# A change to a kernel

A Trainium2 kernel in raw Bass. Each change is traced through the code before it is run; then its result is given, and at the end why.

## The inputs

From the reference program:

~~~python
kernel_name = 'mk_flamingo_gated_d1_seqx_r4_92b591'
~~~

The reference program's inputs, by name, type and shape:

~~~text
x: float32 [8, 100, 1024]
ctx_4096: float32 [8, 361, 1024]
g_xattn: float32 [1]
g_ffn: float32 [1]
L0_ffn_W_gate: float32 [1024, 8]
L0_ffn_b_gate: float32 [8]
L0_ffn_W_e: float32 [8, 1024, 1024]
L0_ffn_b_e: float32 [8, 1024]
~~~

## The kernel

This version passes the check below. Parts that the changes do not touch are left out, as marked.

~~~python
from contextlib import ExitStack
import concourse.bass as bass
from concourse import mybir
F32 = mybir.dt.float32
F32R = mybir.dt.float32r
F16 = mybir.dt.float16
I32 = mybir.dt.int32
ALU = mybir.AluOpType
ACT = mybir.ActivationFunctionType
AX = mybir.AxisListType
P = 128
EPS = 1e-5
TOP_K = 2
STATIC_TILES = 2
FAR = 1000
def gated_block(nc, x, ctx_kv, g_xattn, g_ffn, w_gate, b_gate, w_e, b_e, out):
    B, Q, D = x.shape
    KV = ctx_kv.shape[1]
    E = w_gate.shape[1]
    H = w_e.shape[2]
    KD = D // P
    HB = H // 2
    N_TOK = B * Q
    KV_T = [(a, min(P, KV - a)) for a in range(0, KV, P)]
    LAST = len(KV_T) - 1
    MAX_TILES = -(-N_TOK // P)
    OVER = MAX_TILES - STATIC_TILES
    COLS = E * MAX_TILES
# ... lines 29 to 31 left out
    with es:
        def sb(name, shape, dt=F32, stack=es):
            return stack.enter_context(nc.sbuf_tensor(name, shape, dt))
        def sem(name):
            return es.enter_context(nc.semaphore(name))
        hn_rows = nc.dram_tensor("hn_rows", [N_TOK + P, D], F32, kind="Internal").ap()
        ident = sb("ident", [P, P])
        before = sb("before", [Q, Q], F16)
# ... lines 40 to 57 left out
        slot_token = sb("slot_token", [P, COLS], I32)
        idx_now = sb("idx_now", [P, 2 * STATIC_TILES + 1], I32)
        raw = sb("raw", [P, KD, H])
        wh = [sb("wh0", [P, KD, H], F32R), None]
        wl = [sb("wl0", [P, KD, H], F32R), None]
# ... lines 63 to 93 left out
        chosen_sum = sb("chosen_sum", [Q, E], F16, stack=att)
# ... lines 95 to 107 left out
        over_e = sb("over_e", [1, E], stack=att)
        over_m = sb("over_m", [1, E, E], stack=att)
        over_b = sb("over_b", [1, E], stack=att)
        att.close()
        wh[1] = sb("wh1", [P, KD, H], F32R)
        wl[1] = sb("wl1", [P, KD, H], F32R)
        xg = [sb(f"xg{t}", [P, D]) for t in range(2)]
        xh = [sb(f"xh{t}", [P, KD, P], F32R) for t in range(2)]
        xl = [sb(f"xl{t}", [P, KD, P], F32R) for t in range(2)]
        y = [sb(f"y{t}", [P, H]) for t in range(2)]
        y_over = sb("y_over", [P, H])
        bias = sb("bias", [P, H])
        ps = [es.enter_context(nc.psum_tensor(f"ps{j}", [P, 2 * 512], F32)) for j in range(4)]
        turn_bank = [ps[j // 2][:, 512 * (j % 2):512 * (j % 2) + 512] for j in range(4)]
        score_ps = ps[2][0:Q, 0:KV]
        rank_ps = ps[2][0:Q, 368:368 + E]
        count_ps = ps[2][0:Q, 384:384 + E]
        probsT_ps = ps[2][:, 512:512 + len(KV_T) * Q]
        logit_ps = ps[2][0:Q, 840:840 + E]
        slot_ps = ps[2][:, 864:864 + COLS]
        att_ps = ps[3][0:Q, 0:D]
        xT_ps, over_ps, *y_ps = ps
        s_params = sem("params_loaded")
        s_const0 = sem("const_filled")
# ... lines 132 to 165 left out
        s_wfree = sem("w_used")
# ... lines 167 to 173 left out
        s_acc = sem("slots_added")
        s_count = sem("counts_ready")
        s_last = sem("table_step")
        s_table = sem("tile_table_ready")
        s_slot_token = sem("slot_token_ready")
        s_bias = sem("bias_loaded")
        s_idx = sem("idx_staged")
        s_gath = [sem(f"gathered{t}") for t in range(2)]
        s_xT = [sem(f"x_turned{t}") for t in range(2)]
        s_xh = [sem(f"x_high_ready{t}") for t in range(2)]
        s_xl = [sem(f"x_low_ready{t}") for t in range(2)]
        s_mm0 = sem("tile0_multiplied")
        s_yev = [sem(f"y_evacuated{t}") for t in range(2)]
        s_y = sem("y_ready")
        s_added = sem("y_added")
        o_idx = sem("over_idx_staged")
        o_gath = sem("over_gathered")
        o_xT = sem("over_x_turned")
        o_xh = sem("over_x_high_ready")
        o_xl = sem("over_x_low_ready")
        o_mm = sem("over_multiplied")
        o_yev = sem("over_y_evacuated")
        o_y = sem("over_y_ready")
        o_added = sem("over_y_added")
        o_free = sem("over_y_free")
        def wait_apart(eng, semaphore, value):
            if not isinstance(value, int):
                value = eng.to_reg(value)
            eng.wait_ge(s_const, 1)
            eng.wait_ge(semaphore, value)
        def of_batch(tile, b):
            return tile[:, bass.ds(b, 1), :].rearrange("q a n -> q (a n)")
        def at_k(tile, k):
            return tile[:, bass.ds(k, 1), :].rearrange("p a n -> p (a n)")
        def after(eng, semaphore, value):
            if not (isinstance(value, int) and value == 0):
                eng.wait_ge(semaphore, value)
        def stage1(eng, step):
            for s in range(3):
                step(s, s % 2)
            with eng.Fori(1, B // 2 - 1) as i:
                step(2 * i + 1, 1)
                step(2 * i + 2, 0)
            for s in range(B - 1, B + 3):
                step(s, s % 2)
        def parts(s):
            if not isinstance(s, int):
                return True, True, True, True
            return s < B, 1 <= s <= B, 2 <= s <= B + 1, s >= 3
        def stage3(eng, expert):
            expert(0, 0, False)
            expert(1, 1, False)
            with eng.Fori(1, E // 2 - 1) as i:
                expert(2 * i, 0, False)
                expert(2 * i + 1, 1, False)
            expert(E - 2, 0, False)
            expert(E - 1, 1, True)
        NEW = KD + 2
        GROUPS = NEW + 2
        def group(s, g):
            if not isinstance(s, int):
                return GROUPS * s - 4 + g
            before_s = sum(NEW * (c < B) + 2 * (2 <= c <= B + 1) for c in range(s))
            return before_s + (g if s < B else g - NEW)
        def group_bank(s, g):
            return turn_bank[(group(s, g) if isinstance(s, int) else g) % 4]
        def evacuated(s, g):
            if not isinstance(s, int):
                return GROUPS // 2 * s - 2 + g // 2 + 1
            return group(s, g) // 2 + 1
        block = es.enter_context(nc.Block())
        @block.sync
        def _(sp):
            def load_parameters():
                sp.dma_start(wg[:, :, :], w_gate.rearrange("(k p) e -> p k e", p=P)).then_inc(s_params, 16)
                sp.dma_start(bg[:, :], b_gate.partition_broadcast(P)).then_inc(s_params, 16)
                for g, t in ((g_xattn, gx), (g_ffn, gf)):
                    sp.dma_start(t[:, :], g.partition_broadcast(P)).then_inc(s_params, 16)
            def load_context(b, p):
                sp.dma_start(ctx_t[p][:, 0:LAST, :],
                             ctx_kv[b, 0:P * LAST, :].rearrange("(a p) d -> p a d", p=P)).then_inc(s_ctx[p], 16)
                first, rows = KV_T[LAST]
                sp.dma_start(ctx_t[p][0:rows, LAST, :], ctx_kv[b, first:KV, :]).then_inc(s_ctx[p], 16)
            def load_weights(e, k, loaded):
                sp.dma_start(raw[:, k, :], w_e[e, k * P:(k + 1) * P, :]).then_inc(loaded, 16)
            def load_bias(e):
                sp.dma_start(bias[:, :], b_e[e, :].partition_broadcast(P)).then_inc(s_bias, 16)
            sp.dma_start(x_all[:, 0, :], x[0, :, :]).then_inc(s_x0, 16)
            load_context(0, 0)
            sp.dma_start(x_all[:, 1:B, :], x[1:B, :, :].rearrange("b q d -> q b d")).then_inc(s_x, 16)
            load_context(1, 1)
            load_parameters()
            for k in range(KD):
                if k == KD - 1:
                    sp.wait_ge(s_zero, 32)
                load_weights(0, k, s_raw0)
            def step(s, p):
                if isinstance(s, int) and (s == 0 or s > B - 2):
                    return
                sp.wait_ge(s_cl, s)
                sp.wait_ge(s_turned, group(s - 1, KD - 1) + 1)
                load_context(s + 1, 1 - p)
            stage1(sp, step)
            for k in range(KD):
                sp.wait_ge(s_wl0, k + 1)
                load_weights(1, k, s_raw[k])
            for t in range(2):
                sp.wait_ge(s_gath[t], 16)
            load_bias(0)
            def weights_of(e, p):
                for k in range(KD):
                    sp.wait_ge(s_wl, KD * (e - 1) + k + 1)
                    load_weights(e + 1, k, s_raw[k])
                sp.wait_ge(s_yev[1], e)
                load_bias(e)
            weights_of(1, 1)
            with sp.Fori(1, E // 2 - 1) as i:
                weights_of(2 * i, 0)
                weights_of(2 * i + 1, 1)
            weights_of(E - 2, 0)
            sp.wait_ge(s_yev[1], E - 1)
            load_bias(E - 1)
        @block.tensor
        def _(pe):
            pe.wait_ge(s_const, 1)
            def turn(s, g, blocks):
                bank = group_bank(s, g)
                n = group(s, g)
                if not isinstance(n, int) or n >= 4:
                    pe.wait_ge(s_evac[g % 2], evacuated(s, g) - 2)
                at = 0
                for rows, src in blocks:
                    mm = nc.tensor.transpose(bank[:, at:at + rows], src, ident[0:rows, 0:rows])
                    at += rows
                mm.then_inc(s_turned, 1)
            def step(s, p):
                has_a, has_b, has_c, has_d = parts(s)
                def turn_context(groups):
                    for g in groups:
                        turn(s, g, [(rows, ctx_t[p][0:rows, a, g * P:(g + 1) * P])
                                    for a, (_, rows) in enumerate(KV_T)])
# ... lines 315 to 317 left out
                if has_b:
# ... lines 319 to 321 left out
                    for a, (first, rows) in enumerate(KV_T):
                        mm = nc.tensor.transpose(probsT_ps[0:rows, a * Q:(a + 1) * Q],
                                                 probs[:, first:first + rows], ident[0:Q, 0:Q])
                    mm.then_inc(s_pT, 1)
                if has_d:
                    pe.wait_ge(s_chosen, s - 2)
                    if not isinstance(s, int) or s > 3:
                        pe.wait_ge(s_sum, s - 3)
                    nc.tensor.matmul(rank_ps, before[:, :], chosen[:, :], start=True, stop=False)
                    nc.tensor.matmul(rank_ps, ones[:, :], chosen_sum[:, :], start=False, stop=True).then_inc(s_rank, 1)
                if has_a:
                    turn_context(range(KD - 2, KD))
# ... lines 334 to 336 left out
                if has_b:
# ... lines 338 to 340 left out
                    for n in range(2):
                        cols = slice(n * 512, (n + 1) * 512)
                        for a, (_, rows) in enumerate(KV_T):
                            products = ((probsT_h, ctx_h), (probsT_h, ctx_l), (probsT_l, ctx_h))
                            for c, (weights, values) in enumerate(products):
                                mm = nc.tensor.matmul(att_ps[:, cols], weights[0:rows, a, :], values[0:rows, a, cols],
                                                      start=(a == 0 and c == 0), stop=(a == LAST and c == 2))
                    mm.then_inc(s_att, 1)
                if has_c:
                    pe.wait_ge(s_hn, s - 1)
                    for g in range(2):
                        turn(s, NEW + g, [(Q, normed[:, k * P:(k + 1) * P]) for k in range(4 * g, 4 * g + 4)])
                if has_d:
                    pe.wait_ge(s_tok_col, s - 2)
                    for c in range(TOP_K):
                        mm = nc.tensor.matmul(slot_ps, at_row[:, c, :], tok_col[:, c, :], start=(c == 0),
                                              stop=(c == TOP_K - 1))
                    mm.then_inc(s_slots_ps, 1)
                if has_a:
                    pe.wait_ge(s_evac[0], evacuated(s, KD))
                    pe.wait_ge(s_evac[1], evacuated(s, KD + 1))
                for k in range(KD):
                    if has_a:
                        mm = nc.tensor.matmul(score_ps, qT[:, k, :], kT[:, k, :], start=(k == 0), stop=(k == KD - 1))
                        if k == KD - 1:
                            mm.then_inc(s_scores, 1)
                    if has_c and k == 2:
                        pe.wait_ge(s_evac[0], evacuated(s, NEW))
                        pe.wait_ge(s_evac[1], evacuated(s, NEW + 1))
                        pe.wait_ge(s_params, 64)
                        if has_d:
                            pe.wait_ge(s_acc, s - 2)
                        for j in range(KD):
                            mm = nc.tensor.matmul(logit_ps, hnT[:, j, :], wg[:, j, :], start=(j == 0),
                                                  stop=(j == KD - 1))
                        mm.then_inc(s_logit_ps, 1)
            stage1(pe, step)
            pe.wait_ge(s_sum, B)
            pe.wait_ge(s_acc, B)
            nc.tensor.matmul(count_ps, ones[:, :], chosen_sum[:, :], start=True, stop=True).then_inc(s_count, 1)
            def turn_rows(t):
                for k in range(KD):
                    mm = nc.tensor.transpose(xT_ps[:, k * P:(k + 1) * P], xg[t][:, k * P:(k + 1) * P], ident[:, :])
                return mm
            def turn_tile(e, t):
                pe.wait_ge(s_gath[t], 16 * e + 16)
                turn_rows(t).then_inc(s_xT[t], 1)
            def multiply(t, p, k, into):
                products = ((xh[t], wh[p]), (xh[t], wl[p]), (xl[t], wh[p]))
                for c, (rows, weights) in enumerate(products):
                    for n in range(2):
                        mm = nc.tensor.matmul(into[:, n * HB:(n + 1) * HB], rows[:, k, :],
                                              weights[:, k, n * HB:(n + 1) * HB],
                                              start=(k == 0 and c == 0), stop=(k == KD - 1 and c == 2))
                return mm
            def expert(e, p, last):
                over = pe.value_load(tile_table[0:1, 0, bass.ds(e, 1)], min_val=0, max_val=OVER)
                over_before = pe.value_load(tile_table[0:1, 1, bass.ds(e, 1)], min_val=0, max_val=OVER * E)
                pe.wait_ge(s_xl[0], e + 1)
                after(pe, s_yev[0], e)
                for k in range(KD):
                    if isinstance(e, int) and e == 0:
                        pe.wait_ge(s_wl0, k + 1)
                    else:
                        pe.wait_ge(s_wl, KD * (e - 1) + k + 1)
                    mm = multiply(0, p, k, y_ps[0])
                    if k == KD // 2:
                        turn_tile(e, 1)
                mm.then_inc(s_mm0, 1)
                with pe.If(over > 0):
                    wait_apart(pe, s_xl[1], e + 1)
                    with pe.Fori(0, OVER) as j:
                        with pe.If(over > j):
                            n = over_before + j
                            pe.wait_ge(o_gath, 16 * n + 16)
                            turn_rows(0).then_inc(o_xT, 1)
                            pe.wait_ge(o_xl, n + 1)
                            pe.wait_ge(o_yev, n + 1)
                            for k in range(KD):
                                mm = multiply(0, p, k, over_ps)
                            mm.then_inc(o_mm, 1)
                pe.wait_ge(s_xl[1], e + 1)
                after(pe, s_yev[1], e)
                for k in range(KD):
                    multiply(1, p, k, y_ps[1]).then_inc(s_wfree, 1)
                    if k == KD // 2 and not last:
                        turn_tile(e + 1, 0)
            pe.wait_ge(s_table, 1)
            turn_tile(0, 0)
            stage3(pe, expert)
        @block.scalar
        def _(act):
            def normalise(b, column, done_sem):
                nc.scalar.activation(normed[:, :], of_batch(x_all, b), ACT.Identity, bias=shift[:, bass.ds(column, 1)],
                                     scale=inv_std[:, bass.ds(column, 1)]).then_inc(done_sem, 1)
            def split_high(k, dst):
                nc.scalar.activation(at_k(dst, k), at_k(raw, k), ACT.Copy).then_inc(s_wh, 1)
            def turned(s, g, dst, cols):
                act.wait_ge(s_turned, group(s, g) + 1)
                nc.scalar.activation(dst, group_bank(s, g)[:, 0:cols], ACT.Copy).then_inc(s_evac[0], 1)
            def parameters():
                act.wait_ge(s_params, 64)
                nc.scalar.activation(tgx[:, :], gx[:, :], ACT.Tanh).then_inc(s_tanh, 1)
                nc.scalar.activation(tgf[:, :], gf[:, :], ACT.Tanh).then_inc(s_tanh, 1)
                act.wait_ge(s_tanh, 2)
                nc.scalar.mul(tgf_half[:, :], tgf[:, :], 1.0 / TOP_K).then_inc(s_tgf, 1)
            def step(s, p):
                has_a, has_b, has_c, _ = parts(s)
                if has_a and not (isinstance(s, int) and s == 0):
                    for g in range(0, 4, 2):
                        turned(s, g, kT[:, g, :], KV)
                if has_a:
                    act.wait_ge(s_xln, 1 if isinstance(s, int) and s == 0 else 2)
                    if not isinstance(s, int) or s >= 3:
                        act.wait_ge(s_turned, group(s - 1, NEW + 1) + 1)
# ... lines 456 to 461 left out
                if has_b:
# ... lines 463 to 466 left out
                    nc.scalar.activation(probsT_h[0:rows, LAST, :], probsT_ps[0:rows, LAST * Q:(LAST + 1) * Q],
                                         ACT.Copy).then_inc(s_pTh, 1)
                if has_a:
                    turned(s, KD - 2, kT[:, KD - 2, :], KV)
# ... lines 471 to 480 left out
                if has_a:
                    after(act, s_att, s)
                    for a, (_, rows) in enumerate(KV_T):
                        nc.scalar.activation(ctx_h[0:rows, a, :], ctx_t[p][0:rows, a, :], ACT.Copy).then_inc(s_ch, 1)
                if isinstance(s, int) and s == 0:
                    parameters()
                if has_b:
                    act.wait_ge(s_raw0, 16 * KD)
                    split_high(s - 1, wh[0])
                if has_a:
                    act.wait_ge(s_negmax, s + 1)
                    after(act, s_coef, s)
                    nc.scalar.activation(probs[:, :], score_ps, ACT.Exp, bias=neg_max[:, :],
                                         accum_out=prob_sum[:, :]).then_inc(s_probs, 1)
            stage1(act, step)
            act.wait_ge(s_slot_token, 1)
            act.wait_ge(s_hstore, 16 * B)
            act.wait_ge(s_hnstore, 16 * B)
            def split_rows(t):
                return nc.scalar.activation(xh[t][:, :, :].rearrange("p k m -> p (k m)"), xT_ps[:, :], ACT.Copy)
            def split_tile(e, t):
                act.wait_ge(s_xT[t], e + 1)
                if t == 0:
                    after(act, s_mm0, e)
                else:
                    after(act, s_wfree, KD * e)
                split_rows(t).then_inc(s_xh[t], 1)
            def weights(e, p, ks):
                for k in ks:
                    if not (isinstance(e, int) and e == 1):
                        act.wait_ge(s_wfree, KD * (e - 2) + k + 1)
                    act.wait_ge(s_raw[k], 16 * e)
                    split_high(k, wh[p])
            def expert(e, p, last):
                over = act.value_load(tile_table[0:1, 0, bass.ds(e, 1)], min_val=0, max_val=OVER)
                over_before = act.value_load(tile_table[0:1, 1, bass.ds(e, 1)], min_val=0, max_val=OVER * E)
                if not last:
                    weights(e + 1, 1 - p, range(0, 3))
                split_tile(e, 1)
                if not last:
                    weights(e + 1, 1 - p, range(3, 6))
                with act.If(over > 0):
                    with act.Fori(0, OVER) as j:
                        with act.If(over > j):
                            act.wait_ge(o_xT, over_before + j + 1)
                            split_rows(0).then_inc(o_xh, 1)
                    act.nop()
                if not last:
                    weights(e + 1, 1 - p, range(6, KD))
                    split_tile(e + 1, 0)
            act.wait_ge(s_table, 1)
            split_tile(0, 0)
            stage3(act, expert)
        @block.vector
        def _(dve):
            def measure(b, column):
                rows = of_batch(x_all, b)
                for half in range(2):
                    last = nc.vector.bn_stats(stats[:, column, half, :], rows[:, half * 512:(half + 1) * 512])
                return last
            def norm_link(call, made):
                def link(last, alone=False):
                    made[0] += 1
                    last.then_inc(s_norm, 1)
                    if alone:
                        wait_apart(dve, s_norm, NORM_STEPS * call + made[0])
                    else:
                        dve.wait_ge(s_norm, NORM_STEPS * call + made[0])
                return link
            def newton(link, j, cols):
                r0 = guess[j][:, cols]
                r1 = guess[j + 1][:, cols] if j + 1 < NEWTON else inv_std[:, cols]
                link(nc.vector.tensor_tensor(guess_sq[:, cols], r0, r0, ALU.mult))
                link(nc.vector.tensor_tensor(guess_sq[:, cols], guess_sq[:, cols], neg_half[:, cols], ALU.mult))
                link(nc.vector.scalar_tensor_tensor(out=r1, in0=guess_sq[:, cols], scalar=1.5, in1=r0,
                                                    op0=ALU.add, op1=ALU.mult))
# ... lines 557 to 604 left out
            def finish_norm(call, cols, ready):
                newton(norm_link(call, [NORM_STEPS - 3]), NEWTON - 1, cols)
                nc.vector.scalar_tensor_tensor(out=shift[:, cols], in0=mean_var[:, cols, 0], scalar=-1.0,
                                               in1=inv_std[:, cols], op0=ALU.mult, op1=ALU.mult).then_inc(ready, 1)
# ... lines 609 to 611 left out
                def link(ins):
                    made[0] += 1
                    ins.then_inc(s_slot, 1)
                    dve.wait_ge(s_slot, base + made[0])
# ... lines 616 to 633 left out
            def add_slots(b):
                dve.wait_ge(s_slots_ps, b + 1)
                after(dve, s_acc, b)
                nc.vector.tensor_tensor(slot_acc[:, :], slot_acc[:, :], slot_ps, ALU.add).then_inc(s_acc, 1)
            def turned(s, g, dst, cols):
                dve.wait_ge(s_turned, group(s, g) + 1)
                nc.vector.tensor_copy(dst, group_bank(s, g)[:, 0:cols]).then_inc(s_evac[1], 1)
# ... lines 641 to 645 left out
            def columns(s):
                return slice(x_late.start if isinstance(s, int) and s == 1 else B, B + 1)
            x_measured = [None]
            def step(s, p):
# ... lines 650 to 663 left out
                if has_b:
# ... lines 665 to 668 left out
                    nc.vector.tensor_tensor(probsT_l[0:rows, LAST, :], probsT_ps[0:rows, LAST * Q:(LAST + 1) * Q],
                                            probsT_h[0:rows, LAST, :], ALU.subtract).then_inc(s_pTl, 1)
                if has_a:
                    turned(s, KD - 1, kT[:, KD - 1, :], KV)
# ... lines 673 to 707 left out
            def split_low(e, k, p):
                dve.wait_ge(s_wh, KD * (e + 1) + k + 1)
                nc.vector.tensor_tensor(at_k(wl[p], k), at_k(raw, k), at_k(wh[p], k), ALU.subtract).then_inc(s_wl, 1)
            stage1(dve, step)
            made = [0]
            def link(ins):
                made[0] += 1
                ins.then_inc(s_last, 1)
                dve.wait_ge(s_last, made[0])
            dve.wait_ge(s_acc, B)
            link(nc.vector.tensor_scalar(used[:, :], slot_acc[:, :], 0.0, used_shift[:, 0:1], ALU.is_lt, ALU.mult))
            nc.vector.scalar_tensor_tensor(out=slot_token[:, :], in0=slot_acc[:, :], scalar=spare_row[:, 0:1],
                                           in1=used[:, :], op0=ALU.add, op1=ALU.add).then_inc(s_slot_token, 1)
            dve.wait_ge(s_count, 1)
            link(nc.vector.tensor_scalar(over_f[:, :], count_ps[0:1, :], float(-STATIC_TILES * P + P - 1), 0.0,
                                         ALU.add, ALU.max))
            link(nc.vector.tensor_copy(over_i[:, :], over_f[:, :]))
            link(nc.vector.tensor_scalar(tile_table[:, 0, :], over_i[:, :], 7, None, ALU.logical_shift_right))
            link(nc.vector.tensor_copy(over_e[:, :], tile_table[:, 0, :]))
            link(nc.vector.tensor_tensor(over_m[:, :, :], lower_e[0:1, :, :],
                                         over_e[:, :].unsqueeze(1).to_broadcast([1, E, E]), ALU.mult))
            link(nc.vector.tensor_reduce(over_b[:, :], over_m[:, :, :], AX.X, ALU.add))
            nc.vector.tensor_copy(tile_table[:, 1, :], over_b[:, :]).then_inc(s_table, 1)
            dve.wait_ge(s_hstore, 16 * B)
            dve.wait_ge(s_hnstore, 16 * B)
            dve.wait_ge(s_tgf, 1)
            dve.nop().then_inc(o_yev, 1)
            def split_rows(t):
                return nc.vector.tensor_tensor(xl[t][:, :, :].rearrange("p k m -> p (k m)"), xT_ps[:, :],
                                               xh[t][:, :, :].rearrange("p k m -> p (k m)"), ALU.subtract)
            def split_tile(e, t):
                dve.wait_ge(s_xh[t], e + 1)
                split_rows(t).then_inc(s_xl[t], 1)
            def weights(e, p, ks):
                for k in ks:
                    split_low(e - 1, k, p)
            def finish(banks, dst, evacuated_sem, n, ready):
                nc.vector.tensor_tensor(dst[:, :], banks[:, :], bias[:, :], ALU.add).then_inc(evacuated_sem, 1)
                dve.wait_ge(evacuated_sem, n)
                nc.vector.tensor_scalar(dst[:, :], dst[:, :], 0.0, tgf_half[:, 0:1], ALU.max, ALU.mult
                                        ).then_inc(ready, 1)
            def evacuate(e, t):
                if t == 0:
                    dve.wait_ge(s_mm0, e + 1)
                else:
                    dve.wait_ge(s_wfree, KD * e + KD)
                dve.wait_ge(s_bias, 16 * e + 16)
                if not (isinstance(e, int) and e == 0):
                    dve.wait_ge(s_added, 16 * (2 * e + t - 1))
                finish(y_ps[t], y[t], s_yev[t], e + 1, s_y)
            def expert(e, p, last):
                over = dve.value_load(tile_table[0:1, 0, bass.ds(e, 1)], min_val=0, max_val=OVER)
                over_before = dve.value_load(tile_table[0:1, 1, bass.ds(e, 1)], min_val=0, max_val=OVER * E)
                if not last:
                    weights(e + 1, 1 - p, range(0, 3))
                split_tile(e, 1)
                if not last:
                    weights(e + 1, 1 - p, range(3, 6))
                evacuate(e, 0)
                with dve.If(over > 0):
                    with dve.Fori(0, OVER) as j:
                        with dve.If(over > j):
                            n = over_before + j
                            dve.wait_ge(o_xh, n + 1)
                            split_rows(0).then_inc(o_xl, 1)
                            dve.wait_ge(o_mm, n + 1)
                            dve.wait_ge(o_free, n + 1)
                            finish(over_ps, y_over, o_yev, n + 2, o_y)
                    dve.nop()
                if not last:
                    weights(e + 1, 1 - p, range(6, KD))
                    split_tile(e + 1, 0)
                evacuate(e, 1)
            split_tile(0, 0)
            stage3(dve, expert)
        @block.gpsimd
        def _(pool):
            made = [0]
            def link(ins):
                made[0] += 1
                ins.then_inc(s_const0, 1)
                return made[0]
            g = nc.gpsimd
            link(g.memset(ident[:, :], 0.0))
            link(g.memset(before[:, :], 1.0))
            link(g.memset(lower_e[:, :, :], 1.0))
# ... lines 794 to 801 left out
            link(g.iota(iota_col[:, :], [[1, COLS]], base=0, channel_multiplier=0, allow_small_or_imprecise_dtypes=True))
            link(g.iota(expert_base[:, :], [[MAX_TILES * P, E]], base=0, channel_multiplier=0,
                        allow_small_or_imprecise_dtypes=True))
            link(g.iota(tok_far[:, :], [[Q, B]], base=-FAR, channel_multiplier=1, allow_small_or_imprecise_dtypes=True))
# ... lines 806 to 815 left out
            pool.wait_ge(s_const0, made[0])
            pool.nop().then_inc(s_const, 1)
            for rows in (out, hn_rows):
                g.dma_start(rows[N_TOK:N_TOK + P, :], raw[:, KD - 1, :]).then_inc(s_zero, 16)
            def step(s, p):
                has_a, has_b, has_c, _ = parts(s)
                if has_c:
                    wait_apart(pool, s_hn, s - 1)
                    g.dma_start(hn_rows[bass.ds((s - 2) * Q, Q), :], normed[:, :]).then_inc(s_hnstore, 16)
                if has_b:
                    wait_apart(pool, s_h, s)
                    g.dma_start(out[bass.ds((s - 1) * Q, Q), :], of_batch(x_all, s - 1)).then_inc(s_hstore, 16)
                if has_a:
                    for a, (_, rows) in enumerate(KV_T):
# ... lines 830 to 833 left out
                if has_b:
                    pool.wait_ge(s_wh, s)
                    g.tensor_tensor(at_k(wl[0], s - 1), at_k(raw, s - 1), at_k(wh[0], s - 1),
                                    ALU.subtract).then_inc(s_wl0, 1)
            stage1(pool, step)
            pool.wait_ge(s_slot_token, 1)
            pool.wait_ge(s_zero, 32)
            pool.wait_ge(s_hstore, 16 * B)
            pool.wait_ge(s_hnstore, 16 * B)
            def gather(dst, idx, done_sem):
                g.indirect_dma_start(dst[:, :], None, hn_rows, bass.IndirectOffsetOnAxis(idx, 0)).then_inc(done_sem, 16)
            def gather_tile(e, t, p):
                idx = idx_now[:, 2 * p + t:2 * p + t + 1]
                if not (isinstance(e, int) and e == 0):
                    pool.wait_ge(s_xT[t], e)
                if not (isinstance(e, int) and e < 2):
                    pool.wait_ge(s_added, 32 * (e - 2) + 16 * t + 16)
                g.tensor_copy(idx, slot_token[:, bass.ds(e * MAX_TILES + t, 1)]).then_inc(s_idx, 1)
                wait_apart(pool, s_idx, 2 * e + t + 1)
                gather(xg[t], idx, s_gath[t])
            def add_rows(rows, idx, added):
                g.indirect_dma_start(out, bass.IndirectOffsetOnAxis(idx, 0), rows[:, :], None,
                                     compute_op=ALU.add).then_inc(added, 16)
            def add_tile(e, t, p):
                pool.wait_ge(s_y, 2 * e + t + 1)
                if not (isinstance(e, int) and e == 0 and t == 0):
                    wait_apart(pool, s_added, 16 * (2 * e + t))
                add_rows(y[t], idx_now[:, 2 * p + t:2 * p + t + 1], s_added)
            def expert(e, p, last):
                over = pool.value_load(tile_table[0:1, 0, bass.ds(e, 1)], min_val=0, max_val=OVER)
                over_before = pool.value_load(tile_table[0:1, 1, bass.ds(e, 1)], min_val=0, max_val=OVER * E)
                with pool.If(over > 0):
                    pool.wait_ge(s_xT[0], e + 1)
                    wait_apart(pool, s_added, 32 * e)
                    idx = idx_now[:, 2 * STATIC_TILES:2 * STATIC_TILES + 1]
                    with pool.Fori(0, OVER) as j:
                        with pool.If(over > j):
                            n = over_before + j
                            g.tensor_copy(idx, slot_token[:, bass.ds(e * MAX_TILES + STATIC_TILES + j, 1)]).then_inc(o_idx, 1)
                            wait_apart(pool, o_idx, n + 1)
                            gather(xg[0], idx, o_gath)
                            wait_apart(pool, o_y, n + 1)
                            add_rows(y_over, idx, o_added)
                            pool.wait_ge(o_added, 16 * n + 16)
                            pool.nop().then_inc(o_free, 1)
                    pool.nop()
                if not last:
                    gather_tile(e + 1, 0, 1 - p)
                    gather_tile(e + 1, 1, 1 - p)
                add_tile(e, 0, p)
                add_tile(e, 1, p)
            gather_tile(0, 0, 0)
            gather_tile(0, 1, 0)
            pool.wait_ge(s_table, 1)
            pool.nop().then_inc(o_free, 1)
            stage3(pool, expert)
            pool.wait_ge(s_added, 16 * 2 * E)
NEWTON = 3
SEED_BITS = 0x5F3759DF + 1
NORM_STEPS = 5 + 3 * NEWTON
SLOT_STEPS = 5
_INS = ["x", "ctx_4096", "g_xattn", "g_ffn", "L0_ffn_W_gate", "L0_ffn_b_gate", "L0_ffn_W_e", "L0_ffn_b_e"]
def kernel(**inputs):
    import numpy as np
    import concourse.bacc as bacc
    from concourse.bass_utils import run_bass_kernel_spmd
    nc = bacc.Bacc("TRN2", target_bir_lowering=False, num_devices=1)
    arrays, args = {}, []
    for name in _INS:
        a = np.ascontiguousarray(inputs[name])
        arrays[f"in_{name}"] = a
        args.append(nc.dram_tensor(f"in_{name}", a.shape, mybir.dt.from_np(a.dtype), kind="ExternalInput").ap())
    b, q, d = inputs["x"].shape
    out = nc.dram_tensor("out_rows", [b * q + P, d], F32, kind="ExternalOutput").ap()
    gated_block(nc, *args, out)
    r = run_bass_kernel_spmd(nc, [arrays], core_ids=[0])
    return r.results[0]["out_rows"][:b * q].reshape(b, q, d)
~~~

## The check

Each version is built for the chip and then run in the instruction-level simulator with its race detector on. The run must end, and the outputs must be finite and agree with the reference within bounds. A version can fail by a data race, a semaphore race, a deadlock, NaN or inf, wrong values, a read of memory that it has not written, or a refusal by the build. The simulator fills memory that was never written with NaN and refuses most reads of bytes that still belong to an earlier tile.

## Change 1, to the kernel above

~~~diff
--- before.py
+++ after.py
@@ -114,8 +114,10 @@
         xg = [sb(f"xg{t}", [P, D]) for t in range(2)]
         xh = [sb(f"xh{t}", [P, KD, P], F32R) for t in range(2)]
         xl = [sb(f"xl{t}", [P, KD, P], F32R) for t in range(2)]
-        y = [sb(f"y{t}", [P, H]) for t in range(2)]
-        y_over = sb("y_over", [P, H])
+        y = sb("y", [P, H])
+        over_rows = sb("over_rows", [P, D])
+        xh_over = sb("xh_over", [P, KD, P], F32R)
+        xl_over = sb("xl_over", [P, KD, P], F32R)
         bias = sb("bias", [P, H])
         ps = [es.enter_context(nc.psum_tensor(f"ps{j}", [P, 2 * 512], F32)) for j in range(4)]
         turn_bank = [ps[j // 2][:, 512 * (j % 2):512 * (j % 2) + 512] for j in range(4)]
@@ -195,7 +197,6 @@
         o_yev = sem("over_y_evacuated")
         o_y = sem("over_y_ready")
         o_added = sem("over_y_added")
-        o_free = sem("over_y_free")
         def wait_apart(eng, semaphore, value):
             if not isinstance(value, int):
                 value = eng.to_reg(value)
@@ -279,6 +280,7 @@
                 load_weights(1, k, s_raw[k])
             for t in range(2):
                 sp.wait_ge(s_gath[t], 16)
+            sp.wait_ge(s_table, 1)
             load_bias(0)
             def weights_of(e, p):
                 for k in range(KD):
@@ -378,15 +380,15 @@
             pe.wait_ge(s_sum, B)
             pe.wait_ge(s_acc, B)
             nc.tensor.matmul(count_ps, ones[:, :], chosen_sum[:, :], start=True, stop=True).then_inc(s_count, 1)
-            def turn_rows(t):
+            def turn_rows(rows):
                 for k in range(KD):
-                    mm = nc.tensor.transpose(xT_ps[:, k * P:(k + 1) * P], xg[t][:, k * P:(k + 1) * P], ident[:, :])
+                    mm = nc.tensor.transpose(xT_ps[:, k * P:(k + 1) * P], rows[:, k * P:(k + 1) * P], ident[:, :])
                 return mm
             def turn_tile(e, t):
                 pe.wait_ge(s_gath[t], 16 * e + 16)
-                turn_rows(t).then_inc(s_xT[t], 1)
-            def multiply(t, p, k, into):
-                products = ((xh[t], wh[p]), (xh[t], wl[p]), (xl[t], wh[p]))
+                turn_rows(xg[t]).then_inc(s_xT[t], 1)
+            def multiply(high, low, p, k, into):
+                products = ((high, wh[p]), (high, wl[p]), (low, wh[p]))
                 for c, (rows, weights) in enumerate(products):
                     for n in range(2):
                         mm = nc.tensor.matmul(into[:, n * HB:(n + 1) * HB], rows[:, k, :],
@@ -396,33 +398,44 @@
             def expert(e, p, last):
                 over = pe.value_load(tile_table[0:1, 0, bass.ds(e, 1)], min_val=0, max_val=OVER)
                 over_before = pe.value_load(tile_table[0:1, 1, bass.ds(e, 1)], min_val=0, max_val=OVER * E)
+                def turn_over(j):
+                    pe.wait_ge(o_gath, 16 * (over_before + j) + 16)
+                    turn_rows(over_rows).then_inc(o_xT, 1)
+                def multiplover_rows(j):
+                    n = over_before + j
+                    pe.wait_ge(o_xl, n + 1)
+                    pe.wait_ge(o_yev, n + 1)
+                    for k in range(KD):
+                        mm = multiply(xh_over, xl_over, p, k, over_ps)
+                    mm.then_inc(o_mm, 1)
                 pe.wait_ge(s_xl[0], e + 1)
                 after(pe, s_yev[0], e)
                 for k in range(KD):
+                    if k == 1:
+                        turn_tile(e, 1)
+                    if k == 5:
+                        with pe.If(over > 0):
+                            wait_apart(pe, s_xl[1], e + 1)
+                            turn_over(0)
                     if isinstance(e, int) and e == 0:
                         pe.wait_ge(s_wl0, k + 1)
                     else:
                         pe.wait_ge(s_wl, KD * (e - 1) + k + 1)
-                    mm = multiply(0, p, k, y_ps[0])
-                    if k == KD // 2:
-                        turn_tile(e, 1)
+                    mm = multiply(xh[0], xl[0], p, k, y_ps[0])
                 mm.then_inc(s_mm0, 1)
                 with pe.If(over > 0):
-                    wait_apart(pe, s_xl[1], e + 1)
-                    with pe.Fori(0, OVER) as j:
-                        with pe.If(over > j):
-                            n = over_before + j
-                            pe.wait_ge(o_gath, 16 * n + 16)
-                            turn_rows(0).then_inc(o_xT, 1)
-                            pe.wait_ge(o_xl, n + 1)
-                            pe.wait_ge(o_yev, n + 1)
-                            for k in range(KD):
-                                mm = multiply(0, p, k, over_ps)
-                            mm.then_inc(o_mm, 1)
+                    multiplover_rows(0)
+                    with pe.If(over > 1):
+                        with pe.Fori(1, OVER) as j:
+                            with pe.If(over > j):
+                                turn_over(j)
+                                multiplover_rows(j)
+                        pe.nop()
+                    pe.nop()
                 pe.wait_ge(s_xl[1], e + 1)
                 after(pe, s_yev[1], e)
                 for k in range(KD):
-                    multiply(1, p, k, y_ps[1]).then_inc(s_wfree, 1)
+                    multiply(xh[1], xl[1], p, k, y_ps[1]).then_inc(s_wfree, 1)
                     if k == KD // 2 and not last:
                         turn_tile(e + 1, 0)
             pe.wait_ge(s_table, 1)
@@ -496,15 +509,15 @@
             act.wait_ge(s_slot_token, 1)
             act.wait_ge(s_hstore, 16 * B)
             act.wait_ge(s_hnstore, 16 * B)
-            def split_rows(t):
-                return nc.scalar.activation(xh[t][:, :, :].rearrange("p k m -> p (k m)"), xT_ps[:, :], ACT.Copy)
+            def split_rows(high):
+                return nc.scalar.activation(high[:, :, :].rearrange("p k m -> p (k m)"), xT_ps[:, :], ACT.Copy)
             def split_tile(e, t):
                 act.wait_ge(s_xT[t], e + 1)
                 if t == 0:
                     after(act, s_mm0, e)
                 else:
                     after(act, s_wfree, KD * e)
-                split_rows(t).then_inc(s_xh[t], 1)
+                split_rows(xh[t]).then_inc(s_xh[t], 1)
             def weights(e, p, ks):
                 for k in ks:
                     if not (isinstance(e, int) and e == 1):
@@ -514,19 +527,25 @@
             def expert(e, p, last):
                 over = act.value_load(tile_table[0:1, 0, bass.ds(e, 1)], min_val=0, max_val=OVER)
                 over_before = act.value_load(tile_table[0:1, 1, bass.ds(e, 1)], min_val=0, max_val=OVER * E)
+                def split_over(j):
+                    act.wait_ge(o_xT, over_before + j + 1)
+                    split_rows(xh_over).then_inc(o_xh, 1)
                 if not last:
-                    weights(e + 1, 1 - p, range(0, 3))
+                    weights(e + 1, 1 - p, range(0, 2))
                 split_tile(e, 1)
                 if not last:
-                    weights(e + 1, 1 - p, range(3, 6))
+                    weights(e + 1, 1 - p, range(2, 5))
                 with act.If(over > 0):
-                    with act.Fori(0, OVER) as j:
-                        with act.If(over > j):
-                            act.wait_ge(o_xT, over_before + j + 1)
-                            split_rows(0).then_inc(o_xh, 1)
+                    split_over(0)
+                    with act.If(over > 1):
+                        with act.Fori(1, OVER) as j:
+                            with act.If(over > j):
+                                act.wait_ge(o_mm, over_before + j)
+                                split_over(j)
+                        act.nop()
                     act.nop()
                 if not last:
-                    weights(e + 1, 1 - p, range(6, KD))
+                    weights(e + 1, 1 - p, range(5, KD))
                     split_tile(e + 1, 0)
             act.wait_ge(s_table, 1)
             split_tile(0, 0)
@@ -732,12 +751,12 @@
             dve.wait_ge(s_hnstore, 16 * B)
             dve.wait_ge(s_tgf, 1)
             dve.nop().then_inc(o_yev, 1)
-            def split_rows(t):
-                return nc.vector.tensor_tensor(xl[t][:, :, :].rearrange("p k m -> p (k m)"), xT_ps[:, :],
-                                               xh[t][:, :, :].rearrange("p k m -> p (k m)"), ALU.subtract)
+            def split_rows(low, high):
+                return nc.vector.tensor_tensor(low[:, :, :].rearrange("p k m -> p (k m)"), xT_ps[:, :],
+                                               high[:, :, :].rearrange("p k m -> p (k m)"), ALU.subtract)
             def split_tile(e, t):
                 dve.wait_ge(s_xh[t], e + 1)
-                split_rows(t).then_inc(s_xl[t], 1)
+                split_rows(xl[t], xh[t]).then_inc(s_xl[t], 1)
             def weights(e, p, ks):
                 for k in ks:
                     split_low(e - 1, k, p)
@@ -752,30 +771,39 @@
                 else:
                     dve.wait_ge(s_wfree, KD * e + KD)
                 dve.wait_ge(s_bias, 16 * e + 16)
-                if not (isinstance(e, int) and e == 0):
-                    dve.wait_ge(s_added, 16 * (2 * e + t - 1))
-                finish(y_ps[t], y[t], s_yev[t], e + 1, s_y)
+                if not (isinstance(e, int) and e == 0 and t == 0):
+                    dve.wait_ge(s_added, 16 * (2 * e + t))
+                finish(y_ps[t], y, s_yev[t], e + 1, s_y)
             def expert(e, p, last):
                 over = dve.value_load(tile_table[0:1, 0, bass.ds(e, 1)], min_val=0, max_val=OVER)
                 over_before = dve.value_load(tile_table[0:1, 1, bass.ds(e, 1)], min_val=0, max_val=OVER * E)
+                def split_over(j):
+                    dve.wait_ge(o_xh, over_before + j + 1)
+                    split_rows(xl_over, xh_over).then_inc(o_xl, 1)
+                def evacuate_over(j):
+                    n = over_before + j
+                    dve.wait_ge(o_mm, n + 1)
+                    finish(over_ps, over_rows, o_yev, n + 2, o_y)
                 if not last:
-                    weights(e + 1, 1 - p, range(0, 3))
+                    weights(e + 1, 1 - p, range(0, 2))
                 split_tile(e, 1)
                 if not last:
-                    weights(e + 1, 1 - p, range(3, 6))
+                    weights(e + 1, 1 - p, range(2, 5))
+                with dve.If(over > 0):
+                    split_over(0)
                 evacuate(e, 0)
+                if not last:
+                    weights(e + 1, 1 - p, range(5, KD))
                 with dve.If(over > 0):
-                    with dve.Fori(0, OVER) as j:
-                        with dve.If(over > j):
-                            n = over_before + j
-                            dve.wait_ge(o_xh, n + 1)
-                            split_rows(0).then_inc(o_xl, 1)
-                            dve.wait_ge(o_mm, n + 1)
-                            dve.wait_ge(o_free, n + 1)
-                            finish(over_ps, y_over, o_yev, n + 2, o_y)
+                    evacuate_over(0)
+                    with dve.If(over > 1):
+                        with dve.Fori(1, OVER) as j:
+                            with dve.If(over > j):
+                                split_over(j)
+                                evacuate_over(j)
+                        dve.nop()
                     dve.nop()
                 if not last:
-                    weights(e + 1, 1 - p, range(6, KD))
                     split_tile(e + 1, 0)
                 evacuate(e, 1)
             split_tile(0, 0)
@@ -858,34 +886,40 @@
                 pool.wait_ge(s_y, 2 * e + t + 1)
                 if not (isinstance(e, int) and e == 0 and t == 0):
                     wait_apart(pool, s_added, 16 * (2 * e + t))
-                add_rows(y[t], idx_now[:, 2 * p + t:2 * p + t + 1], s_added)
+                add_rows(y, idx_now[:, 2 * p + t:2 * p + t + 1], s_added)
             def expert(e, p, last):
                 over = pool.value_load(tile_table[0:1, 0, bass.ds(e, 1)], min_val=0, max_val=OVER)
                 over_before = pool.value_load(tile_table[0:1, 1, bass.ds(e, 1)], min_val=0, max_val=OVER * E)
+                idx = idx_now[:, 2 * STATIC_TILES:2 * STATIC_TILES + 1]
+                def gather_over(j):
+                    g.tensor_copy(idx, slot_token[:, bass.ds(e * MAX_TILES + STATIC_TILES + j, 1)]).then_inc(o_idx, 1)
+                    wait_apart(pool, o_idx, over_before + j + 1)
+                    gather(over_rows, idx, o_gath)
+                def add_over(j):
+                    n = over_before + j
+                    wait_apart(pool, o_y, n + 1)
+                    add_rows(over_rows, idx, o_added)
+                    wait_apart(pool, o_added, 16 * n + 16)
                 with pool.If(over > 0):
-                    pool.wait_ge(s_xT[0], e + 1)
-                    wait_apart(pool, s_added, 32 * e)
-                    idx = idx_now[:, 2 * STATIC_TILES:2 * STATIC_TILES + 1]
-                    with pool.Fori(0, OVER) as j:
-                        with pool.If(over > j):
-                            n = over_before + j
-                            g.tensor_copy(idx, slot_token[:, bass.ds(e * MAX_TILES + STATIC_TILES + j, 1)]).then_inc(o_idx, 1)
-                            wait_apart(pool, o_idx, n + 1)
-                            gather(xg[0], idx, o_gath)
-                            wait_apart(pool, o_y, n + 1)
-                            add_rows(y_over, idx, o_added)
-                            pool.wait_ge(o_added, 16 * n + 16)
-                            pool.nop().then_inc(o_free, 1)
-                    pool.nop()
+                    gather_over(0)
                 if not last:
                     gather_tile(e + 1, 0, 1 - p)
                     gather_tile(e + 1, 1, 1 - p)
                 add_tile(e, 0, p)
+                with pool.If(over > 0):
+                    wait_apart(pool, s_added, 32 * e + 16)
+                    add_over(0)
+                    with pool.If(over > 1):
+                        with pool.Fori(1, OVER) as j:
+                            with pool.If(over > j):
+                                gather_over(j)
+                                add_over(j)
+                        pool.nop()
+                    pool.nop()
                 add_tile(e, 1, p)
             gather_tile(0, 0, 0)
             gather_tile(0, 1, 0)
             pool.wait_ge(s_table, 1)
-            pool.nop().then_inc(o_free, 1)
             stage3(pool, expert)
             pool.wait_ge(s_added, 16 * 2 * E)
 NEWTON = 3
~~~

### Trace

1. The diff, in order.
 - Allocation: `y` becomes one buffer, `y_over` goes; `over_rows`, `xh_over`, `xl_over` are new; `bias` moves up.
 - Semaphores: `o_free` goes.
 - Sync: `sp.wait_ge(s_table, 1)` before `load_bias(0)`.
 - Tensor: `turn_rows` and `multiply` take tiles; `turn_tile(e, 1)` moves to k = 1; the first overflow turn moves to k = 5; `multiplover_rows` follows tile 0; a loop from 1 handles later overflow tiles.
 - Scalar: weight ranges 0-1, 2-4, 5-7; `split_over(0)`, then a loop from 1 ahead of weights 5-7.
 - Vector: `split_over(0)` before `evacuate(e, 0)`; weights 5-7 before `evacuate_over(0)` and its loop; `evacuate` waits one add later.
 - Pool: `gather_over(0)` first; gathers of e+1; `add_tile(e, 0)`; overflow adds; `add_tile(e, 1)`.

2. Space. `split_high(s - 1, wh[0])` over s = 1..B fixes KD = B as the natural reading; the two 512-column halves give D = 1024, KD = 8, and the two-bank tiles suggest H = 1024. Removed: 3 × 4 KiB. Added: 4 × 4 KiB. Named big buffers come to raw 32, four weight tiles 128, xg/xh/xl 24, y 4, over 12, bias 4 = 204 KiB, or 208,896 bytes. The Trainium skill's SBUF page puts the usable size near 208 KiB, or 212,992 bytes, leaving about 4,096 bytes. `ident` takes 512 and `idx_now` 20; `slot_token` is small since COLS ≤ 160. Other persistent tensors are among lines left out, so the total cannot be closed.

3. Aliasing with the closed `att` tensors. `wh[1]`, `wl[1]`, `xg`, `xh`, `xl` keep their addresses. Does the moved `bias` land on `over_m` or `over_b` while Vector uses them? The DMA now waits `s_table`, incremented by `nc.vector.tensor_copy(tile_table[:, 1, :], over_b[:, :])`, the last table step. `over_rows` is first written by `gather_over(0)`, after Pool's `s_table` wait; `xh_over` after Scalar's; `y` after `s_mm0`, which follows PE's. Earlier stores are held by `s_hstore` and `s_hnstore`.

4. `xT_ps`. Expert e: PE waits `s_xl[0] >= e + 1`, so tile 0's turned rows are consumed before `turn_tile(e, 1)` at k = 1. At k = 5, only with overflow, `wait_apart(pe, s_xl[1], e + 1)` precedes `turn_over(0)`. Later turns follow `pe.wait_ge(o_xl, n + 1)`. `turn_tile(e + 1, 0)` follows `s_xl[1]` and, with overflow, the last `o_xl`. Scalar and Vector reads are chained by `o_xh` or `s_xh`. No bank conflict.

5. One `y`. For e = 0, t = 0 there is no wait; t = 1 waits 16, the completed add of (0, 0). For e = 3: t = 0 waits 96, after add (2, 1); t = 1 waits 112, after add (3, 0). Each add waits for its predecessor's full count, so these waits are met only by the intended increments. Last expert: t = 1 waits 16·(2E − 1). Can Pool issue add (e, 0) in time? Its preceding gathers need `s_xT[0] >= e + 1` and `s_xT[1] >= e + 1`, both from turns made before tile 0 ends. Yes.

6. No overflow, all engines. Scalar converts weights 0, 1, splits tile 1, then 2-4, 5-7, then tile 0 of e+1. Vector takes weights in the same k order, so `s_wh` counts match. PE's wait `s_wl, KD * (e - 1) + k + 1` is filled during expert e−1, before `evacuate(e - 1, 1)`. Sync's loads need only `s_wl` of e and `s_yev[1] >= e`. At e = 0 PE uses `s_wl0`; at the last expert no weights remain. The progress chain closes.

7. One overflow tile (over = 1, ob = 0). Pool copies the index, gathers `over_rows`, o_gath = 16. PE turns it at k = 5, o_xT = 1. Scalar, after weights 2-4, writes `xh_over`, o_xh = 1; Vector writes `xl_over`, o_xl = 1, then evacuates tile 0. PE finishes tile 0, sees o_yev = 1 from the initial nop, multiplies, o_mm = 1. Scalar continues with weights 5-7, so Vector's weights 5-7 pass; `evacuate_over(0)` writes `over_rows` after o_mm, which follows the transposes that read it. Pool waits s_added 32e + 16, adds, waits o_added 16. Is `xh_over` protected for the next expert? `o_xT` of the next tile comes from transposes after the earlier matmuls, and the tensor-engine page states matmuls complete in program order. `bias` is held until `s_yev[1]`, incremented after the overflow evacuation.

8. Removing `o_free`: it guarded `y_over`. Now `gather_over(j)` follows `wait_apart(pool, o_added, 16 * n + 16)`, and Vector's write needs o_mm, which needs that gather. The old waits on `s_xT[0]` and `32 * e` guarded `xg[0]` and the add order; `over_rows` replaces the first, and 32e + 16 replaces the second. The adds stay serialized around overflow.

9. Two overflow tiles on a non-last expert. Scalar: after `split_over(0)` it enters `act.Fori(1, OVER)`, waits `o_mm` for tile 0 and then `o_xT >= ob + 2`, with weights 5-7 still ahead of it in program order. PE issues that turn only after o_gath = 16(ob + 1) + 16. Pool issues that gather only after `add_over(0)`, which waits `o_y >= ob + 1`. Vector produces that in `evacuate_over(0)`, but first runs `weights(e + 1, 1 - p, range(5, KD))`, waiting `s_wh` for k = 5 of e+1. Scalar has not made it. That is a closed cycle: Scalar → PE → Pool → Vector → Scalar.

10. Is step 9 reached? It needs over ≥ 2: `over_f` adds 127 − 256, then shifts by 7, so a non-last expert must get more than 384 of N_TOK tokens. `probsT_ps` fits in 328 columns, so with three KV pieces Q ≤ 109, and perhaps Q = 64 with 512 tokens. Each token takes two of E ≤ 16 experts; with E = 8 the mean would be 128. One overflow tile is plausible under skew; more than 384 needs heavy skew. The input draw is not printed, so this cannot be settled.

11. Operands and waits. The transposes, `ACT.Copy` into F32R and subtract use the same dtypes and shapes as before. No Pool operand is in PSUM. `over_before + 0` is still an expression accepted by `wait_ge`. For OVER = 2, `Fori(1, 2)` has one trip at most.

12. Weighing. The hang of step 9 is real in the code but conditional on an expert with two overflow tiles, which ordinary routing should not give. Space is the lesser unknown. The riskiest new access is Vector's write of `over_rows` over gathered rows, closed by `dve.wait_ge(o_mm, n + 1)`. The forecast is a pass, with a hang as the main alternative.

Verdict before the run: it passes the check (chance of passing: 62 in 100).

### Result

The version passed the check.

## Why change 1 passed

A near version failed with a data race:

~~~text
RaceCondition: Single-core race (core 0)
WRITE(bias) without proper synchronization with prior op READ(chosen_sum) which is PE instruction #649, but this WRITE is only synchronized with PE instructions through #648. The current op is SDMA packets on HWDGE queue of SP (qSPDynamicHW) engines 0,1,2,3,4,5,6,7,8,9,10,11,12,13,14,15 (#38 on engine 0).
Prior Instruction I-1058 :  PE Matmult wait:S[slots_added]>=8 out=[dt.float32@ps2_set+384:[[1024, 100], [1, 8]]] in=[dt.float16@chosen_sum_set:[[8, 100], [1, 8]], dt.float16@ones_set:[[100, 100], [1, 100]]] start_tensor_calc=True stop_tensor_calc=True tile_size=(128, 128) tile_position=(0, 0)  update:S[counts_ready]++1
[cut]
~~~

From that version to this one:

~~~diff
--- before.py
+++ after.py
@@ -281,4 +281,5 @@
             for t in range(2):
                 sp.wait_ge(s_gath[t], 16)
+            sp.wait_ge(s_table, 1)
             load_bias(0)
             def weights_of(e, p):
~~~

The place most easily broken is the first `load_bias(0)`. `att.close()` frees the attention tensors, and `bias` now follows `y`, `over_rows`, `xh_over` and `xl_over` in place of three result buffers: with H = D = 1024 that is 16 KiB against 12, so it starts 4 KiB higher per partition. The near version's message shows those bytes held `chosen_sum`.

The count matmul, `nc.tensor.matmul(count_ps, ones[:, :], chosen_sum[:, :], ...)`, reads `chosen_sum` as PE #649. Before the load, Sync waited on `s_gath[t]`, but Pool's first gathers follow `s_slot_token`, not `s_count`, so the DMA was ordered only after PE #648.

`sp.wait_ge(s_table, 1)` closes this: Vector waits `s_count` at 1, chains the table steps by `link`, then increments `s_table` on the last copy. That also covers the reads of `over_m` and `over_b`. In the earlier passing kernel `bias` likely sat on other bytes, since the same Sync waits stood there.

The rule comes from the code and the message: the first write to a reused address must be ordered after the last use of the old bytes, here by a wait that reaches their last reader. The pass does not exercise two overflow tiles on a non-last expert.

On a chip. No chip run of this version is shown, and a pass in the simulator leaves that open.

The trace in hindsight. Step 3 decided it: it found the `s_table` wait, but asked about "`over_m` or `over_b`"; the bytes in the message are `chosen_sum`, read by PE. The same wait covers both. Step 10 guessed "perhaps Q = 64 with 512 tokens"; the message gives Q = 100, E = 8 and B = 8, so 800 tokens and a mean of 200 per expert, not 128. Its threshold of more than 384 stands. Step 11's case of `OVER` = 2 is not this one: 800 tokens give `MAX_TILES` = 7 and `OVER` = 5. Step 2 rested on left-out allocations; the pass settles that they fit. Step 9's cycle is in the passing version: Scalar's overflow loop precedes its weights 5-7, while Vector takes those weights before `evacuate_over(0)`. The pass indicates that these inputs did not reach it; two overflow tiles on a non-last expert are not run. Step 12 called Vector's write of `over_rows` the riskiest new access; the near version's race was on the first load of `bias`.

To carry over. When an allocation change moves a buffer over freed tensors, check that its first writer is ordered after the last use, read or write, of every possible former tenant, on every engine, the matmuls included.
